# A change to a kernel

A Trainium2 kernel in raw Bass. Each change is traced through the code before it is run; then its result is given, and at the end why.

## The inputs

From the reference program:

~~~python
kernel_name = 'mk_adj_ffn_d1_adj_256_64fb1c'
~~~

The reference program's inputs, by name, type and shape:

~~~text
x: float32 [8, 2048, 256]
adj: int32 [8, 2048, 2048]
L0_gnn_W: float32 [512, 256]
L0_gnn_b: float32 [256]
L0_ffn_W_fx: float32 [512, 256]
L0_ffn_b_fx: float32 [512]
L0_ffn_W_x: float32 [512, 256]
L0_ffn_b_x: float32 [512]
L0_ffn_W_slice: float32 [64, 64]
L0_ffn_b_slice: float32 [64]
L0_ffn_temperature: float32 [1, 8, 1, 1]
L0_ffn_hy_in_w: float32 [1168, 512]
L0_ffn_hy_conv_w: float32 [640, 3]
L0_ffn_hy_conv_b: float32 [640]
L0_ffn_hy_dt_bias: float32 [8]
L0_ffn_hy_A_log: float32 [8]
L0_ffn_hy_D: float32 [8]
L0_ffn_hy_fcD_w: float32 [8, 512]
L0_ffn_hy_norm_w: float32 [512]
L0_ffn_hy_out_w: float32 [512, 512]
L0_ffn_out_w: float32 [256, 512]
L0_ffn_out_b: float32 [256]
~~~

## The kernel

This version passes the check below. Parts that the changes do not touch are left out, as marked.

~~~python
from contextlib import ExitStack
import concourse.bass as bass
from concourse import mybir
F32 = mybir.dt.float32
BF16 = mybir.dt.bfloat16
I32 = mybir.dt.int32
U32 = mybir.dt.uint32
ALU = mybir.AluOpType
ACT = mybir.ActivationFunctionType
AX_X = mybir.AxisListType.X
P = 128
B, N, C = 8, 2048, 256
H, HP, G = 8, 64, 64
DI = H * HP
NS = 64
CONV = DI + 2 * NS
K3 = 3
S = 25
TILES = N // P
PAIRS = TILES // 2
SEG = 8
NSEG = N // SEG
CAND = S + 1
TOP = 32
ROWS = N + 1
LN_EPS = 1e-5
BIG = 3.0e38
TOTAL = B * TILES
LAG = TILES + 4
def adj_ffn(nc, x, adj, gnn_w, gnn_b, wfx_t, b_fx, w_x, b_x, wslice_t, b_slice, temperature,
            in_w_t, conv_w, conv_b, dt_bias, a_log, d_skip, fcd_t, norm_w, hyout_t, out_w_t, out_b, out):
    x_rows = x.rearrange("b n c -> (b n) c")
    out_rows = out.rearrange("b n c -> (b n) c")
    adj_rows = adj.rearrange("b n m -> (b n) m")
    tables = [nc.dram_tensor(f"normed_table{j}", (ROWS, C), F32, kind="Internal").ap() for j in range(2)]
    x2_rows = nc.dram_tensor("x2_rows", (B * N, C), F32, kind="Internal").ap()
    turned = nc.dram_tensor("turned_weights", (B * N, DI), F32, kind="Internal").ap()
    with ExitStack() as ctx:
        def sb(name, shape, dt=F32):
            return ctx.enter_context(nc.sbuf_tensor("sb_" + name, shape, dt))
        def sem(name):
            return ctx.enter_context(nc.semaphore(name))
        bank = [ctx.enter_context(nc.psum_tensor(f"bank{i}", [P, 512], F32)) for i in range(8)]
# ... lines 44 to 76 left out
        w_out = sb("w_out", [P, 4, C])
# ... lines 78 to 144 left out
        ot_pair = sb("ot_pair", [P, 4, P])
        mix = sb("mix", [P, 4, C])
# ... lines 147 to 194 left out
        norm_used = sem("norm_used")
# ... lines 196 to 199 left out
        swcur_free = sem("swcur_free")
        final_psum = sem("final_psum")
        out_ready = sem("out_ready")
# ... lines 203 to 210 left out
        z_used = sem("z_used")
        scanned = sem("scanned")
        xs_copied = sem("xs_copied")
        mix2_psum = sem("mix2_psum")
        mix_half = sem("mix_half")
        sums_opened = sem("sums_opened")
        v3_ready = sem("v3_ready")
# ... lines 218 to 224 left out
        spread_copied = sem("spread_copied")
# ... lines 226 to 235 left out
        mix_psum = sem("mix_psum")
        mix_ready = sem("mix_ready")
        N_WEIGHTS = 20
        N_SLICE_LOADS = 7
        block = ctx.enter_context(nc.Block())
        def exists(m):
            return not isinstance(m, int) or 0 <= m < TOTAL
        def pairs(eng, b, start, pair, *flags):
            with eng.Fori(start, PAIRS - 2) as i:
                pair(b, i, 1, *flags)
            pair(b, PAIRS - 2, 2, *flags)
            pair(b, PAIRS - 1, 0, *flags)
        def over_batches(eng, pair):
            pair(0, 0, 1, False, False)
            pairs(eng, 0, 1, pair, False, False)
            for i in range(2):
                pair(1, i, 1, False, True)
            pairs(eng, 1, 2, pair, True, False)
            with eng.Fori(2, B - 1) as b:
                for i in range(2):
                    pair(b, i, 1, True, True)
                pairs(eng, b, 2, pair, True, False)
            for i in range(2):
                pair(B - 1, i, 0, True, True)
            with eng.Fori(2, PAIRS - 3) as i:
                pair(B - 1, i, 0, True, False)
            for i in range(PAIRS - 3, PAIRS):
                pair(B - 1, i, 0, True, False)
        def over_batches_by_table(eng, pair):
            pair(0, 0, 1, False, 0)
            pairs(eng, 0, 1, pair, False, 0)
            with eng.Fori(0, 2) as i:
                pair(1, i, 1, False, 1)
            pairs(eng, 1, 2, pair, True, 1)
            with eng.Fori(0, (B - 4) // 2) as j:
                for own in range(2):
                    pairs(eng, 2 * j + 2 + own, 0, pair, True, own)
            pairs(eng, B - 2, 0, pair, True, 0)
            with eng.Fori(0, PAIRS - 3) as i:
                pair(B - 1, i, 0, True, 1)
            for i in range(PAIRS - 3, PAIRS):
                pair(B - 1, i, 0, True, 1)
        def to_normalise(p, s, prepare):
            if prepare == 2:
                return [(slot, p + PAIRS + s) for slot in range(2)]
            return [(s, p + PAIRS)] if prepare else []
        @block.sync
        def _(sp):
# ... lines 284 to 329 left out
            ):
                sp.dma_start(dst, src).then_inc(weights_landed, 16)
            for m in range(1, 6):
                sp.wait_ge(adj_used, m)
                sp.dma_start(adj_t[:, :], adj_rows[m * P:(m + 1) * P, :]).then_inc(adj_landed, 16)
            def load_to_finish(m, s, loads):
                sp.wait_ge(swcur_free, m + 1)
                sp.wait_ge(swt_stored[s], 16 * loads + 16)
                sp.dma_start(sw_cur[:, s, :], turned[bass.ds(m * P, P), :]).then_inc(swcur_landed[s], 16)
                sp.wait_ge(out_ready, m + 1)
                sp.wait_ge(x2_stored[s], 16 * loads + 16)
                sp.dma_start(x2_back[:, s, :], x2_rows[bass.ds(m * P, P), :]).then_inc(x2_landed[s], 16)
            def store_finished(m, s):
                sp.wait_ge(out_ready, m + 3)
                sp.dma_start(out_rows[bass.ds(m * P, P), :], out_t[:, s, :]).then_inc(out_stored[s], 16)
            def pair(b, i, prepare, finish, own):
                p = b * PAIRS + i
                for s in range(2):
                    n = 2 * p + s
                    sp.wait_ge(xn_free, n + 1)
                    sp.wait_ge(table_stored[s], 16 * (p + 2))
                    sp.dma_start(xn_t[:, s, :], tables[own][bass.ds((2 * i + s) * P, P), :]).then_inc(xn_landed[s], 16)
                    if exists(n + 1):
                        sp.wait_ge(x_free, n + 1)
                        sp.dma_start(x_t[:, 1 - s, :], x_rows[bass.ds((n + 1) * P, P), :]
                                     ).then_inc(x_landed[1 - s], 16)
                    for slot, q in to_normalise(p, s, prepare):
                        sp.wait_ge(normed_ready, 2 * q + slot - 1)
                        sp.dma_start(ln_x[:, slot, :], x_rows[bass.ds((2 * q + slot) * P, P), :]
                                     ).then_inc(lnx_landed[slot], 16)
                    if finish:
                        load_to_finish(n - LAG, s, p - LAG // 2 + 1)
                    for slot, q in to_normalise(p, s, prepare):
                        row = (2 * i + s if prepare == 1 else 2 * (i + s) + slot) * P
                        sp.wait_ge(normed_ready, 2 * q + slot + 1)
                        sp.dma_start(tables[1 - own][bass.ds(row, P), :], ln_out[:, slot, :]
                                     ).then_inc(table_stored[slot], 16)
                    sp.wait_ge(x2_ready, n + 1)
                    sp.dma_start(x2_rows[bass.ds(n * P, P), :], x2[:, s, :]).then_inc(x2_stored[s], 16)
                    if finish:
                        store_finished(n - LAG, s)
                    if exists(n + 6):
                        sp.wait_ge(adj_used, n + 6)
                        sp.dma_start(adj_t[:, :], adj_rows[bass.ds((n + 6) * P, P), :]).then_inc(adj_landed, 16)
# ... lines 374 to 386 left out
            for s in range(2):
                sp.wait_ge(out_stored[s], 16 * (TOTAL // 2 + 1))
                sp.wait_ge(table_stored[s], 16 * (TOTAL // 2 + 1))
                sp.wait_ge(swt_stored[s], 16 * (TOTAL // 2 + 1))
                sp.wait_ge(x2_stored[s], 16 * (TOTAL // 2 + 1))
            sp.wait_ge(zero_rows_stored, 32)
        @block.gpsimd
        def _(pool):
            steps = [0]
            def stepped(ins):
                steps[0] += 1
                ins.then_inc(const_step, 1)
            def wait_steps():
                pool.wait_ge(const_step, steps[0])
            stepped(pool.memset(ident[:, :], 0.0))
            stepped(pool.memset(shift[:, :, :], 0.0))
# ... lines 403 to 418 left out
            def diagonal(view, base, pattern, fill=1.0):
                stepped(pool.affine_select(out=view, in_=view, compare_op=ALU.not_equal, fill=fill, base=base,
                                           pattern=pattern, channel_multiplier=1))
# ... lines 422 to 438 left out
            def pair(b, i, prepare, finish, own):
                p = b * PAIRS + i
                for s in range(2):
                    n = 2 * p + s
                    pool.wait_ge(table_stored[0], 16 * (PAIRS * (b + 1) + 1))
                    pool.wait_ge(table_stored[1], 16 * (PAIRS * (b + 1) + 1))
                    pool.wait_ge(gather_free, n + 1)
                    pool.wait_ge(indices_ready, n + 1)
                    pool.sem_inc(gathers_begun, 1)
                    for k in range(S):
                        pool.indirect_dma_start(
                            out=gathered[:, s, k * C:(k + 1) * C], out_offset=None, in_=tables[own],
                            in_offset=bass.IndirectOffsetOnAxis(ap=indices[:, s, k:k + 1], axis=0),
                        ).then_inc(rows_gathered[s], 16)
            over_batches_by_table(pool, pair)
        @block.vector
        def _(v):
            def ln1_stats(s, loads):
                v.wait_ge(lnx_landed[s], 16 * loads)
                v.bn_stats(stats1[:, s, :], ln_x[:, s, :])
                v.drain()
                v.bn_aggr(mv1[:, s, :], stats1[:, s, :]).then_inc(ln1_var_ready, 1)
            def make_keys(m):
                v.wait_ge(bits_psum, m + 1)
                v.scalar_tensor_tensor(out=keys[:, :], in0=bank[7][:, C:2 * C], scalar=0.0, in1=seg_base[:, :],
                                       op0=ALU.is_gt, op1=ALU.mult)
                v.drain()
                v.tensor_tensor(keys[:, :], keys[:, :], bank[7][:, C:2 * C], ALU.add).then_inc(keys_ready, 1)
            def top32(*jobs):
                for r in range(TOP // 8):
                    v.drain()
                    for best, values in jobs:
                        v.max(best[:, 8 * r:8 * r + 8], values)
                    if r < TOP // 8 - 1:
                        v.drain()
                        for best, values in jobs:
                            v.match_replace(values, best[:, 8 * r:8 * r + 8], values, 0.0)
# ... lines 476 to 492 left out
            def table_indices(s):
                v.tensor_scalar(indices[:, s, 0:S], first[:, 0:S], -1.0, float(N), ALU.mult, ALU.add
                                ).then_inc(indices_ready, 1)
            def maximum_floor(s):
                v.tensor_scalar(floor[:, s:s + 1], first[:, S:S + 1], 0.0, -BIG, ALU.is_gt, ALU.mult)
# ... lines 498 to 551 left out
            v.sem_inc(setup_done, 1)
            def finish_tile(m, s, q):
                v.wait_ge(x2_landed[s], 16 * (q + 1))
                v.wait_ge(out_stored[s], 16 * (q + 1))
                v.wait_ge(final_psum, m + 1)
                v.tensor_tensor(out_t[:, s, :], x2_back[:, s, :], bank[7][:, 0:C], ALU.add).then_inc(out_ready, 1)
            def head_maxima(m):
                v.wait_ge(logits_psum, m + 1)
                v.tensor_reduce(head_max[:, :], bank[5][:, :].rearrange("p (h g) -> p h g", h=H), AX_X, ALU.max)
                v.drain()
                v.tensor_scalar(head_neg[:, :], head_max[:, :], -1.0, None, ALU.mult).then_inc(max_ready, 1)
            def slice_weights(m):
                v.wait_ge(exp_ready, m + 1)
                v.reciprocal(head_rec[:, :], head_sum[:, :])
                v.drain()
                v.tensor_tensor(sw[:, :].rearrange("p (h g) -> p h g", h=H),
                                expo[:, :].rearrange("p (h g) -> p h g", h=H),
                                head_rec[:, :].unsqueeze(2).to_broadcast([P, H, G]), ALU.mult
                                ).then_inc(sw_ready, 1)
            def add_norm(m):
                v.wait_ge(norm_psum, m + 1)
                v.tensor_tensor(norm_sum[:, :], norm_sum[:, :], bank[6][:, 508:512], ALU.add).then_inc(norm_used, 1)
            def pair(b, i, prepare, finish, mixing):
                p = b * PAIRS + i
                for s in range(2):
                    n = 2 * p + s
                    v.wait_ge(rows_gathered[s], 16 * S * (p + 1))
                    if exists(n + 2):
                        table_indices(s)
                    v.tensor_reduce(agg[:, :], gathered[:, s, :].rearrange("p (k c) -> p c k", k=S), AX_X, ALU.max
                                    ).then_inc(gather_free, 1)
                    v.drain()
                    v.tensor_scalar(agg_f[:, :], agg[:, :], floor[:, s:s + 1], None, ALU.max).then_inc(agg_ready, 1)
                    if mixing:
                        mix_steps(b, i, s, 0)
                    if exists(n - 1):
                        head_maxima(n - 1)
                    for slot, q in to_normalise(p, s, prepare):
                        ln1_stats(slot, q + 1)
                    if exists(n + 4):
                        make_keys(n + 4)
                    if exists(n + 2):
                        maximum_floor(s)
                    if exists(n + 4):
                        top32(by_segment, by_column)
                    elif exists(n + 3):
                        top32(by_column)
                    if mixing:
                        mix_steps(b, i, s, 1)
                    if exists(n - 1):
                        slice_weights(n - 1)
                    v.wait_ge(x_landed[s], 16 * (p + 1))
                    v.wait_ge(x2_stored[s], 16 * (p + 1))
                    v.wait_ge(gnn_psum, n + 1)
                    v.scalar_tensor_tensor(out=x2[:, s, :], in0=bank[4][:, 0:C], scalar=0.0, in1=x_t[:, s, :],
                                           op0=ALU.max, op1=ALU.add).then_inc(x2_ready, 1)
                    v.drain()
                    v.bn_stats(stats2[:, :], x2[:, s, :]).then_inc(x_free, 1)
                    v.drain()
                    v.bn_aggr(mv2[:, :], stats2[:, :]).then_inc(ln2_var_ready, 1)
                    if exists(n + 4):
                        unpack_segments()
                    if finish and exists(n - LAG):
                        finish_tile(n - LAG, s, p - LAG // 2)
                    if exists(n - 1):
                        add_norm(n - 1)
                    if mixing:
                        mix_steps(b, i, s, 2)
            def copy_sums(done):
                v.drain()
                v.tensor_copy(snorm[:, :], norm_sum[:, :])
                v.drain()
                v.memset(norm_sum[:, :], 0.0)
                v.wait_ge(sums_psum, done)
                v.tensor_copy(tok_sum[:, 1, :], bank[1][:, :]).then_inc(sums_copied, 1)
            def slice_tokens(done):
                by_head = "p (h c) -> p h c"
                v.wait_ge(slices_psum, done)
                v.tensor_scalar(den[:, :], bank[6][0:G, 0:H], 1e-5, None, ALU.add)
                v.tensor_tensor(u[:, :].rearrange(by_head, h=H), bfx[:, :].rearrange(by_head, h=H),
                                bank[6][0:G, 0:H].unsqueeze(2).to_broadcast([G, H, HP]), ALU.mult)
                v.drain()
                v.reciprocal(rden[:, :], den[:, :])
                v.tensor_tensor(u[:, :], u[:, :], bank[2][0:G, :], ALU.add)
                v.drain()
                v.tensor_tensor(u[:, :].rearrange(by_head, h=H), u[:, :].rearrange(by_head, h=H),
                                rden[:, :].unsqueeze(2).to_broadcast([G, H, HP]), ALU.mult).then_inc(u_ready, 1)
            def conv_taps(done):
                v.wait_ge(v_psum, done)
                taps = conv_bc[:, :].rearrange("p (c k) -> p k c", k=K3)
                for k in range(K3):
                    v.tensor_tensor(v3[:, k, 0:DI], bank[2][0:G, :], taps[:, k, 0:DI], ALU.mult)
                    last = v.tensor_tensor(v3[:, k, DI:CONV], bank[6][0:G, 0:2 * NS], taps[:, k, DI:CONV], ALU.mult)
                last.then_inc(v3_ready, 1)
            def decays(done):
                v.wait_ge(softplus_parts, done)
                v.scalar_tensor_tensor(out=dt_v[:, :], in0=dt_y[:, :], scalar=0.0, in1=dt_l[:, :],
# ... lines 649 to 657 left out
                v.tensor_tensor(z_r, z_r, bank[2][0:G, :], ALU.mult).then_inc(z_used, 1)
            def conv_silu(done):
                v.wait_ge(conv_exp, done)
                v.tensor_scalar(xbc[:, :], xbc[:, :], 1.0, None, ALU.add)
                v.drain()
                v.reciprocal(xbc[:, :], xbc[:, :])
                v.drain()
                v.tensor_tensor(xbc[:, 0:DI], xbc[:, 0:DI], bank[2][:, :], ALU.mult)
                v.tensor_tensor(xbc[:, DI:CONV], xbc[:, DI:CONV], bank[6][:, 0:2 * NS], ALU.mult
                                ).then_inc(xbc_ready, 1)
            def scan_decays(done):
                v.wait_ge(spread_psum, done)
                v.tensor_tensor_scan(prod, bank[2][:, :], delta[:, :, :].rearrange("p h t -> p (h t)"),
                                     0.0, ALU.mult, ALU.add).then_inc(scanned, 1)
            def mixing_weights(done):
                prod3 = prod.rearrange("p (h t) -> p h t", h=H)
                dt_col = bank[6][:, 256:256 + H]
# ... lines 675 to 685 left out
            def gate(done):
# ... lines 687 to 694 left out
                v.drain()
                v.tensor_tensor_reduce(out=ysq, in0=yg, in1=yg, scale=1.0, scalar=0.0,
                                       op0=ALU.mult, op1=ALU.add, accum_out=ss[:, :]).then_inc(ss_ready, 1)
                v.wait_ge(rs_ready, done)
                v.tensor_scalar(yg, yg, rs[:, 1:2], None, ALU.mult).then_inc(yg_ready, 1)
            def pair_outputs(done):
                v.wait_ge(ot_psum, done)
                ot = bank[2][:, 0:4 * G].rearrange("p (m g) -> p m g", m=4)
                v.tensor_copy(ot_pair[0:G, :, 0:G], ot[0:G])
                v.tensor_copy(ot_pair[G:P, :, G:P], ot[G:P]).then_inc(ot_ready, 1)
            def keep_mix(done):
                v.wait_ge(mix2_psum, done)
                v.tensor_copy(mix[:, 2:4, :], bank[2][:, :].rearrange("p (m c) -> p m c", m=2)
                              ).then_inc(mix_ready, 1)
            steps = {(0, 2): (copy_sums,), (1, 0): (slice_tokens,), (1, 1): (conv_taps,), (1, 2): (decays,),
                     (2, 0): (conv_silu,), (2, 1): (scan_decays,), (2, 2): (mixing_weights,), (3, 0): (gate,),
                     (3, 1): (pair_outputs,), (3, 2): (keep_mix,)}
            def mix_steps(b, i, s, point):
                for step in steps.get((2 * i + s, point), ()):
                    step(b)
            over_batches(v, pair)
            head_maxima(TOTAL - 1)
            slice_weights(TOTAL - 1)
            add_norm(TOTAL - 1)
            for m in range(TOTAL - LAG, TOTAL - TILES):
                finish_tile(m, m % 2, m // 2)
            for at in sorted(steps):
                for step in steps[at]:
                    step(B)
            with v.Fori((TOTAL - TILES) // 2, TOTAL // 2) as q:
                for s in range(2):
                    finish_tile(2 * q + s, s, q)
        @block.scalar
        def _(act):
            def normalise(dst, src, mv, part, ready):
                nc.scalar.activation(part[:, 0:1], mv[:, 1:2], ACT.Ln, bias=eps_col[:, 0:1])
                nc.scalar.activation(part[:, 2:3], mv[:, 0:1], ACT.Copy, scale=-1.0)
                act.drain()
                nc.scalar.activation(part[:, 1:2], part[:, 0:1], ACT.Exp, scale=-0.5)
                act.drain()
                nc.scalar.activation(part[:, 3:4], part[:, 2:3], ACT.Identity, scale=part[:, 1:2])
                act.drain()
                nc.scalar.activation(dst, src, ACT.Identity, scale=part[:, 1:2], bias=part[:, 3:4]
                                     ).then_inc(ready, 1)
            def normalise1(m, s, q):
                act.wait_ge(table_stored[s], 16 * (q + 1))
                act.wait_ge(ln1_var_ready, m + 1)
                normalise(ln_out[:, s, :], ln_x[:, s, :], mv1[:, s, :], rstd1, normed_ready)
            def make_mask(m):
                act.wait_ge(adj_landed, 16 * (m + 1))
                if not isinstance(m, int) or m > 0:
                    act.wait_ge(bits_psum, m)
                nc.scalar.activation(mask[:, :], adj_t[:, :], ACT.Sign).then_inc(adj_used, 1)
                act.drain()
                nc.scalar.activation(mask[:, :], mask[:, :], ACT.Square).then_inc(masked, 1)
            def exponentials(m):
                act.wait_ge(max_ready, m + 1)
                for h in range(H):
                    cols = slice(h * G, (h + 1) * G)
                    last = nc.scalar.activation(expo[:, cols], bank[5][:, cols], ACT.Exp, bias=head_neg[:, h:h + 1],
                                                accum_out=head_sum[:, h:h + 1])
                last.then_inc(exp_ready, 1)
            def keep_turned(m, s, q):
                act.wait_ge(swt_stored[s], 16 * (q + 1))
                act.wait_ge(swt_psum, m + 1)
                nc.scalar.activation(swt_out[:, s, :], bank[3][:, :], ACT.Copy).then_inc(swt_kept, 1)
                act.wait_ge(swt_kept, m + 3)
                act.dma_start(turned[bass.ds(m * P, P), :], swt_out[:, s, :]).then_inc(swt_stored[s], 16)
# ... lines 763 to 772 left out
            def pair(b, i, prepare, finish, mixing):
                p = b * PAIRS + i
                for s in range(2):
                    n = 2 * p + s
                    if mixing:
                        mix_steps(b, i, s, 0)
                    if exists(n - 1):
                        exponentials(n - 1)
                    for slot, q in to_normalise(p, s, prepare):
                        normalise1(2 * q + slot, slot, q)
                    act.wait_ge(h_psum, n + 1)
                    nc.scalar.activation(h_t[:, :, :], bank[3][:, :].rearrange("p (m c) -> p m c", m=4), ACT.Copy
                                         ).then_inc(h_ready, 1)
                    if exists(n + 5):
                        make_mask(n + 5)
                    if mixing:
                        mix_steps(b, i, s, 1)
                    if exists(n - 1):
                        keep_turned(n - 1, 1 - s, p - 1 + s)
                    act.wait_ge(ln2_var_ready, n + 1)
                    normalise(xn2[:, s, :], x2[:, s, :], mv2, rstd2, xn2_ready)
                    act.wait_ge(xn2t_psum, n + 1)
                    nc.scalar.activation(xn2_t[:, :, :], bank[4][:, C:2 * C].rearrange("p (m c) -> p m c", m=2),
                                         ACT.Copy).then_inc(xn2t_ready, 1)
                    if mixing:
                        mix_steps(b, i, s, 2)
            def copy_sums(done):
                act.wait_ge(sums_psum, done)
                nc.scalar.activation(tok_sum[:, 0, :], bank[0][:, :], ACT.Copy).then_inc(sums_copied, 1)
            def copy_u(done):
                act.wait_ge(ut_psum, done)
                nc.scalar.activation(u_t[:, :, :], bank[6][:, 0:4 * G].rearrange("p (m g) -> p m g", m=4), ACT.Copy
                                     ).then_inc(ut_ready, 1)
            def softplus(done):
# ... lines 807 to 815 left out
                act.drain()
                nc.scalar.activation(dt_l[:, :], dt_a[:, :], ACT.Ln, bias=ones_col[0:G, 0:1]
                                     ).then_inc(softplus_parts, 1)
                act.wait_ge(log_decay_ready, done)
                nc.scalar.activation(decay[:, :], log_decay[:, :], ACT.Exp).then_inc(decay_ready, 1)
            def conv_exps(done):
                act.wait_ge(conv_psum, done)
                nc.scalar.activation(xbc[:, 0:DI], bank[2][:, :], ACT.Exp, scale=-1.0)
                nc.scalar.activation(xbc[:, DI:CONV], bank[6][:, 0:2 * NS], ACT.Exp, scale=-1.0
                                     ).then_inc(conv_exp, 1)
            def copy_bc(done):
                act.wait_ge(spread_psum, done)
                nc.scalar.activation(bc_t, bank[6][0:G, 0:2 * P], ACT.Copy).then_inc(spread_copied, 1)
            def copy_xs(done):
                act.wait_ge(gram_psum, done)
                nc.scalar.activation(xs_t[:, :, :], bank[2][:, 0:4 * G].rearrange("p (m g) -> p m g", m=4), ACT.Copy
                                     ).then_inc(xs_copied, 1)
            def root_mean_square(done):
                act.wait_ge(ss_ready, done)
                nc.scalar.activation(rs[:, 0:1], ss[:, :], ACT.Ln, scale=1.0 / DI, bias=eps_col[0:G, 0:1])
                act.drain()
                nc.scalar.activation(rs[:, 1:2], rs[:, 0:1], ACT.Exp, scale=-0.5).then_inc(rs_ready, 1)
            def copy_yg(done):
                act.wait_ge(ygt_psum, done)
                nc.scalar.activation(yg_t[:, :, :], bank[6][:, 0:4 * G].rearrange("p (m g) -> p m g", m=4), ACT.Copy
                                     ).then_inc(ygt_ready, 1)
            def keep_mix(done):
                act.wait_ge(mix_psum, done)
                nc.scalar.activation(mix[:, 0:2, :], bank[2][:, :].rearrange("p (m c) -> p m c", m=2), ACT.Copy
                                     ).then_inc(mix_half, 1)
            steps = {(0, 2): (copy_sums,), (1, 1): (copy_u,), (1, 2): (softplus,), (2, 0): (conv_exps,),
                     (2, 1): (copy_bc,), (2, 2): (copy_xs,), (3, 0): (root_mean_square,), (3, 1): (copy_yg,),
                     (3, 2): (keep_mix,)}
            def mix_steps(b, i, s, point):
                for step in steps.get((2 * i + s, point), ()):
                    step(b)
            over_batches(act, pair)
            exponentials(TOTAL - 1)
            keep_turned(TOTAL - 1, 1, TOTAL // 2 - 1)
            for at in sorted(steps):
                for step in steps[at]:
                    step(B)
        @block.tensor
        def _(pe):
            mm = nc.tensor.matmul
            def open_sums():
                for k in range(2):
                    mm(bank[k][:, :], zeros[0:1, 0:P], zeros[0:1, 0:1].to_broadcast([1, DI]), start=True, stop=False,
                       skip_group_check=True)
            def turn(bank_cols, source, size=P):
                return mm(bank_cols, source, ident[0:size, 0:size], start=True, stop=True)
            def finish_tile(m, s, loads, mixes):
                pe.wait_ge(mix_ready, mixes)
                pe.wait_ge(swcur_landed[s], 16 * loads)
                for k in range(4):
                    last = mm(bank[7][:, 0:C], sw_cur[:, s, k * P:(k + 1) * P], mix[:, k, :],
                              start=(k == 0), stop=False)
                last.then_inc(swcur_free, 1)
                mm(bank[7][:, 0:C], ones[:, :], bout[:, :], start=False, stop=True).then_inc(final_psum, 1)
            def pack_bits(m):
                pe.wait_ge(masked, m + 1)
                if not isinstance(m, int) or m > 0:
                    pe.wait_ge(keys_ready, m)
                columns = mask[:, :].rearrange("p (g e) -> p e g", e=SEG)
                for e in range(SEG):
                    last = mm(bank[7][:, C:2 * C], pack[:, e, :], columns[:, e, :], start=(e == 0), stop=(e == SEG - 1))
                last.then_inc(bits_psum, 1)
            def add_slices(m, s):
                pe.wait_ge(sw_ready, m + 1)
                for k in range(4):
                    last = nc.tensor.transpose(bank[3][:, k * P:(k + 1) * P], sw[:, k * P:(k + 1) * P], ident[:, :])
                last.then_inc(swt_psum, 1)
                pe.wait_ge(norm_used, m + 1)
                for k in range(4):
                    last = mm(bank[6][:, 508 + k:509 + k], sw[:, k * P:(k + 1) * P], ones_col[:, :],
                              start=True, stop=True)
                last.then_inc(norm_psum, 1)
                for k in range(2):
                    mm(bank[k][:, :], xn2[:, s, k * P:(k + 1) * P], sw[:, :], start=False, stop=False,
                       skip_group_check=True)
# ... lines 896 to 915 left out
            def pair(b, i, prepare, finish, mixing):
                p = b * PAIRS + i
                for s in range(2):
                    n = 2 * p + s
                    pe.wait_ge(swt_kept, n + 1)
                    pe.wait_ge(xn_landed[s], 16 * (p + 1))
                    for k in range(2):
                        last = nc.tensor.transpose(bank[3][:, k * P:(k + 1) * P], xn_t[:, s, k * P:(k + 1) * P],
                                                   ident[:, :])
                    last.then_inc(xn_free, 1)
                    if mixing:
                        mix_steps(b, i, s, 0)
                    pe.wait_ge(agg_ready, n + 1)
                    for k in range(2):
                        last = nc.tensor.transpose(bank[3][:, (2 + k) * P:(3 + k) * P], agg_f[:, k * P:(k + 1) * P],
                                                   ident[:, :])
                    last.then_inc(h_psum, 1)
                    pe.wait_ge(h_ready, n + 1)
                    for k in range(4):
                        mm(bank[4][:, 0:C], h_t[:, k, :], wg[:, k, :], start=(k == 0), stop=False)
                    mm(bank[4][:, 0:C], ones[:, :], wg_b[:, :], start=False, stop=True).then_inc(gnn_psum, 1)
                    if finish:
                        pe.wait_ge(out_ready, n - LAG + 2)
                    if exists(n + 5):
                        pack_bits(n + 5)
                    else:
                        pe.wait_ge(keys_ready, TOTAL)
                    if finish:
                        finish_tile(n - LAG, s, p - LAG // 2 + 1, b - 1 if mixing else b)
                    if mixing:
                        mix_steps(b, i, s, 1)
                    if exists(n - 1):
                        add_slices(n - 1, 1 - s)
                    pe.wait_ge(xn2_ready, n + 1)
                    for k in range(2):
                        last = nc.tensor.transpose(bank[4][:, C + k * P:C + (k + 1) * P],
                                                   xn2[:, s, k * P:(k + 1) * P], ident[:, :])
                    last.then_inc(xn2t_psum, 1)
                    pe.wait_ge(xn2t_ready, n + 1)
                    for k in range(2):
                        mm(bank[5][:, :], xn2_t[:, k, :], wlog[:, k, :], start=(k == 0), stop=False)
                    mm(bank[5][:, :], ones[:, :], blog[:, :], start=False, stop=True).then_inc(logits_psum, 1)
                    if mixing:
                        pe.wait_ge(norm_used, n + 1)
                        mix_steps(b, i, s, 2)
            def close_sums(done):
                for k in range(2):
                    last = mm(bank[k][:, :], zeros[0:1, 0:P], zeros[0:1, 0:1].to_broadcast([1, DI]), start=False,
                              stop=True, skip_group_check=True)
                last.then_inc(sums_psum, 1)
                pe.wait_ge(sums_copied, 2 * done)
                open_sums()
            def slice_tokens(done):
                for h in range(H):
                    cols = slice(h * HP, (h + 1) * HP)
                    for k in range(2):
                        mm(bank[2][0:G, cols], tok_sum[:, k, cols], wfx[:, k, cols], start=(k == 0), stop=(k == 1))
                for j in range(2):
                    last = mm(bank[6][0:G, 0:H].rearrange("p (m j) -> p j m", j=2)[:, j, :],
                              ident[:, j * G:(j + 1) * G], snorm[:, :], start=True, stop=True)
                last.then_inc(slices_psum, 1)
            def project_in(done):
                pe.wait_ge(u_ready, done)
                for k in range(4):
                    last = turn(bank[6][:, k * G:(k + 1) * G], u[:, k * P:(k + 1) * P], G)
                last.then_inc(ut_psum, 1)
                pe.wait_ge(ut_ready, done)
                for dst, c0, c1 in ((bank[2][0:G, :], DI, 2 * DI), (bank[6][0:G, 0:2 * NS], 2 * DI, DI + CONV)):
                    for k in range(4):
                        last = mm(dst, u_t[:, k, :], w_in[:, k, c0:c1], start=(k == 0), stop=(k == 3))
                last.then_inc(v_psum, 1)
            def project_gate(done):
                pe.wait_ge(v3_ready, done)
                for k in range(4):
                    mm(bank[6][0:G, P:P + G], w_dt[:, k, :], u_t[:, k, :], start=(k == 0), stop=(k == 3))
                for k in range(4):
                    last = mm(bank[2][0:G, :], u_t[:, k, :], w_in[:, k, 0:DI], start=(k == 0), stop=(k == 3))
                last.then_inc(zdt_psum, 1)
            def convolve(done):
                pe.wait_ge(z_used, done)
                for dst, c0, c1 in ((bank[2][:, :], 0, DI), (bank[6][:, 0:2 * NS], DI, CONV)):
                    for k in range(K3):
                        mm(dst, shift[:, k, :], v3[:, k, c0:c1], start=(k == 0), stop=False)
                    last = mm(dst, ones[:, :], convb[:, c0:c1], start=False, stop=True)
                last.then_inc(conv_psum, 1)
            def spread(done):
                pe.wait_ge(decay_ready, done)
                pe.wait_ge(xbc_ready, done)
                for h in range(H):
                    mm(bank[2][:, h * G:(h + 1) * G], head_sel[:, h, :], decay[:, :], start=True, stop=True)
                mm(bank[6][:, 256:256 + H], dt_blocks[:, :], head_of_row[:, :], start=True, stop=True)
                for j in range(2):
                    last = turn(bank[6][0:G, j * P:(j + 1) * P], xbc[:, DI + j * NS:DI + (j + 1) * NS])
                last.then_inc(spread_psum, 1)
                pe.wait_ge(spread_copied, done)
            def correlate(done):
                pe.wait_ge(scanned, done)
                for k in range(4):
                    turn(bank[2][:, k * G:(k + 1) * G], xbc[0:G, k * P:(k + 1) * P], G)
                mm(bank[6][:, 264:264 + P], bc_t[:, 0:P], bc_t[:, P:2 * P], start=True, stop=True
                   ).then_inc(gram_psum, 1)
            def outputs(done):
                pe.wait_ge(xs_copied, done)
                pe.wait_ge(wmix_ready, done)
                for k in range(4):
                    mm(bank[6][0:G, 400:400 + H], xs_t[:, k, :], fcd[:, k, :], start=(k == 0), stop=False)
                mm(bank[6][0:G, 400:400 + H], ones[0:1, 0:G], dskip[:, :], start=False, stop=True)
                for h in range(H):
                    last = mm(bank[2][0:G, h * HP:(h + 1) * HP], w_mix[:, h, :], xbc[:, h * HP:(h + 1) * HP],
                              start=True, stop=True)
                last.then_inc(y_psum, 1)
            def project_out(done):
                pe.wait_ge(yg_ready, done)
                for k in range(4):
                    last = turn(bank[6][:, k * G:(k + 1) * G], yg[:, k * P:(k + 1) * P], G)
                last.then_inc(ygt_psum, 1)
                pe.wait_ge(ygt_ready, done)
                for m in range(4):
                    for k in range(4):
                        last = mm(bank[2][:, m * G:(m + 1) * G], w_hyout[:, k, m * P:(m + 1) * P], yg_t[:, k, :],
                                  start=(k == 0), stop=(k == 3))
                last.then_inc(ot_psum, 1)
            def make_mix(done):
                pe.wait_ge(ot_ready, done)
                for half in range(2):
                    if half == 1:
                        pe.wait_ge(mix_half, done)
                    for m in range(2 * half, 2 * half + 2):
                        last = mm(bank[2][:, (m % 2) * C:(m % 2 + 1) * C], ot_pair[:, m, :], w_out[:, m, :],
                                  start=True, stop=True)
                    last.then_inc((mix_psum, mix2_psum)[half], 1)
            steps = {(0, 2): (close_sums,), (1, 0): (slice_tokens,), (1, 1): (project_in,), (1, 2): (project_gate,),
                     (2, 0): (convolve,), (2, 1): (spread,), (2, 2): (correlate,), (3, 0): (outputs,),
                     (3, 1): (project_out,), (3, 2): (make_mix,)}
            def mix_steps(b, i, s, point):
                for step in steps.get((2 * i + s, point), ()):
                    step(b)
            over_batches(pe, pair)
            add_slices(TOTAL - 1, 1)
            for m in range(TOTAL - LAG, TOTAL - TILES):
                pe.wait_ge(out_ready, m + 2)
                finish_tile(m, m % 2, m // 2 + 1, B - 1)
            for at in sorted(steps):
                for step in steps[at]:
                    step(B)
            with pe.Fori((TOTAL - TILES) // 2, TOTAL // 2) as q:
                for s in range(2):
                    pe.wait_ge(out_ready, 2 * q + s + 2)
                    finish_tile(2 * q + s, s, q + 1, B)
def kernel(x, adj, L0_gnn_W, L0_gnn_b, L0_ffn_W_fx, L0_ffn_b_fx, L0_ffn_W_x, L0_ffn_b_x, L0_ffn_W_slice,
           L0_ffn_b_slice, L0_ffn_temperature, L0_ffn_hy_in_w, L0_ffn_hy_conv_w, L0_ffn_hy_conv_b,
# ... lines 1067 to 1085 left out
    for name, array in arrays.items():
        inputs[f"in_{name}"] = np.ascontiguousarray(array)
        args[name] = nc.dram_tensor(f"in_{name}", array.shape, mybir.dt.from_np(array.dtype),
                                    kind="ExternalInput").ap()
    args["out"] = nc.dram_tensor("out_x", (B, N, C), F32, kind="ExternalOutput").ap()
# ... lines 1091 to 1094 left out
~~~

## The check

Each version is built for the chip and then run in the instruction-level simulator with its race detector on. The run must end, and the outputs must be finite and agree with the reference within bounds. A version can fail by a data race, a semaphore race, a deadlock, NaN or inf, wrong values, a read of memory that it has not written, or a refusal by the build. The simulator fills memory that was never written with NaN and refuses most reads of bytes that still belong to an earlier tile.

## Change 1, to the kernel above

~~~diff
--- before.py
+++ after.py
@@ -26,7 +26,8 @@
 LN_EPS = 1e-5
 BIG = 3.0e38
 TOTAL = B * TILES
-LAG = TILES + 4
+MIX_PAIRS = 5
+LAG = TILES + 2 * MIX_PAIRS
 def adj_ffn(nc, x, adj, gnn_w, gnn_b, wfx_t, b_fx, w_x, b_x, wslice_t, b_slice, temperature,
             in_w_t, conv_w, conv_b, dt_bias, a_log, d_skip, fcd_t, norm_w, hyout_t, out_w_t, out_b, out):
     x_rows = x.rearrange("b n c -> (b n) c")
@@ -211,7 +212,7 @@
         z_used = sem("z_used")
         scanned = sem("scanned")
         xs_copied = sem("xs_copied")
-        mix2_psum = sem("mix2_psum")
+        mix3_psum = sem("mix3_psum")
         mix_half = sem("mix_half")
         sums_opened = sem("sums_opened")
         v3_ready = sem("v3_ready")
@@ -241,32 +242,31 @@
         def exists(m):
             return not isinstance(m, int) or 0 <= m < TOTAL
         def pairs(eng, b, start, pair, *flags):
-            with eng.Fori(start, PAIRS - 2) as i:
-                pair(b, i, 1, *flags)
+            if start < PAIRS - 3:
+                with eng.Fori(start, PAIRS - 2) as i:
+                    pair(b, i, 1, *flags)
+            else:
+                pair(b, start, 1, *flags)
             pair(b, PAIRS - 2, 2, *flags)
             pair(b, PAIRS - 1, 0, *flags)
         def over_batches(eng, pair):
             pair(0, 0, 1, False, False)
             pairs(eng, 0, 1, pair, False, False)
-            for i in range(2):
+            for i in range(MIX_PAIRS):
                 pair(1, i, 1, False, True)
-            pairs(eng, 1, 2, pair, True, False)
+            pairs(eng, 1, MIX_PAIRS, pair, True, False)
             with eng.Fori(2, B - 1) as b:
-                for i in range(2):
+                for i in range(MIX_PAIRS):
                     pair(b, i, 1, True, True)
-                pairs(eng, b, 2, pair, True, False)
-            for i in range(2):
-                pair(B - 1, i, 0, True, True)
-            with eng.Fori(2, PAIRS - 3) as i:
-                pair(B - 1, i, 0, True, False)
-            for i in range(PAIRS - 3, PAIRS):
-                pair(B - 1, i, 0, True, False)
+                pairs(eng, b, MIX_PAIRS, pair, True, False)
+            for i in range(PAIRS):
+                pair(B - 1, i, 0, True, i < MIX_PAIRS)
         def over_batches_by_table(eng, pair):
             pair(0, 0, 1, False, 0)
             pairs(eng, 0, 1, pair, False, 0)
-            with eng.Fori(0, 2) as i:
+            with eng.Fori(0, MIX_PAIRS) as i:
                 pair(1, i, 1, False, 1)
-            pairs(eng, 1, 2, pair, True, 1)
+            pairs(eng, 1, MIX_PAIRS, pair, True, 1)
             with eng.Fori(0, (B - 4) // 2) as j:
                 for own in range(2):
                     pairs(eng, 2 * j + 2 + own, 0, pair, True, own)
@@ -695,6 +695,7 @@
                 v.drain()
                 v.tensor_tensor_reduce(out=ysq, in0=yg, in1=yg, scale=1.0, scalar=0.0,
                                        op0=ALU.mult, op1=ALU.add, accum_out=ss[:, :]).then_inc(ss_ready, 1)
+            def divide_by_root(done):
                 v.wait_ge(rs_ready, done)
                 v.tensor_scalar(yg, yg, rs[:, 1:2], None, ALU.mult).then_inc(yg_ready, 1)
             def pair_outputs(done):
@@ -703,12 +704,13 @@
                 v.tensor_copy(ot_pair[0:G, :, 0:G], ot[0:G])
                 v.tensor_copy(ot_pair[G:P, :, G:P], ot[G:P]).then_inc(ot_ready, 1)
             def keep_mix(done):
-                v.wait_ge(mix2_psum, done)
-                v.tensor_copy(mix[:, 2:4, :], bank[2][:, :].rearrange("p (m c) -> p m c", m=2)
-                              ).then_inc(mix_ready, 1)
-            steps = {(0, 2): (copy_sums,), (1, 0): (slice_tokens,), (1, 1): (conv_taps,), (1, 2): (decays,),
-                     (2, 0): (conv_silu,), (2, 1): (scan_decays,), (2, 2): (mixing_weights,), (3, 0): (gate,),
-                     (3, 1): (pair_outputs,), (3, 2): (keep_mix,)}
+                v.wait_ge(mix_psum, done)
+                v.tensor_copy(mix[:, 2, :], bank[6][:, 0:C])
+                v.wait_ge(mix3_psum, done)
+                v.tensor_copy(mix[:, 3, :], bank[2][:, 0:C]).then_inc(mix_ready, 1)
+            steps = {(1, 0): (copy_sums,), (1, 2): (slice_tokens,), (2, 2): (conv_taps,), (4, 0): (decays,),
+                     (5, 0): (conv_silu,), (5, 2): (scan_decays,), (6, 1): (mixing_weights,), (7, 0): (gate,),
+                     (7, 1): (divide_by_root,), (8, 1): (pair_outputs,), (9, 2): (keep_mix,)}
             def mix_steps(b, i, s, point):
                 for step in steps.get((2 * i + s, point), ()):
                     step(b)
@@ -716,11 +718,12 @@
             head_maxima(TOTAL - 1)
             slice_weights(TOTAL - 1)
             add_norm(TOTAL - 1)
-            for m in range(TOTAL - LAG, TOTAL - TILES):
-                finish_tile(m, m % 2, m // 2)
-            for at in sorted(steps):
-                for step in steps[at]:
-                    step(B)
+            for i in range(MIX_PAIRS):
+                for s in range(2):
+                    mix_steps(B, i, s, 0)
+                    mix_steps(B, i, s, 1)
+                    finish_tile(TOTAL - LAG + 2 * i + s, s, (TOTAL - LAG) // 2 + i)
+                    mix_steps(B, i, s, 2)
             with v.Fori((TOTAL - TILES) // 2, TOTAL // 2) as q:
                 for s in range(2):
                     finish_tile(2 * q + s, s, q)
@@ -794,7 +797,8 @@
                     act.wait_ge(xn2t_psum, n + 1)
                     nc.scalar.activation(xn2_t[:, :, :], bank[4][:, C:2 * C].rearrange("p (m c) -> p m c", m=2),
                                          ACT.Copy).then_inc(xn2t_ready, 1)
-                    if mixing:
+                    if mixing and (2 * i + s, 2) in steps:
+                        act.wait_ge(norm_used, n + 1)
                         mix_steps(b, i, s, 2)
             def copy_sums(done):
                 act.wait_ge(sums_psum, done)
@@ -816,6 +820,7 @@
                 act.drain()
                 nc.scalar.activation(dt_l[:, :], dt_a[:, :], ACT.Ln, bias=ones_col[0:G, 0:1]
                                      ).then_inc(softplus_parts, 1)
+            def exp_decays(done):
                 act.wait_ge(log_decay_ready, done)
                 nc.scalar.activation(decay[:, :], log_decay[:, :], ACT.Exp).then_inc(decay_ready, 1)
             def conv_exps(done):
@@ -843,15 +848,16 @@
                 act.wait_ge(mix_psum, done)
                 nc.scalar.activation(mix[:, 0:2, :], bank[2][:, :].rearrange("p (m c) -> p m c", m=2), ACT.Copy
                                      ).then_inc(mix_half, 1)
-            steps = {(0, 2): (copy_sums,), (1, 1): (copy_u,), (1, 2): (softplus,), (2, 0): (conv_exps,),
-                     (2, 1): (copy_bc,), (2, 2): (copy_xs,), (3, 0): (root_mean_square,), (3, 1): (copy_yg,),
-                     (3, 2): (keep_mix,)}
+            steps = {(1, 0): (copy_sums,), (2, 0): (copy_u,), (3, 2): (softplus,), (4, 2): (exp_decays, conv_exps),
+                     (5, 2): (copy_bc,), (6, 1): (copy_xs,), (7, 0): (root_mean_square,), (7, 2): (copy_yg,),
+                     (9, 2): (keep_mix,)}
             def mix_steps(b, i, s, point):
                 for step in steps.get((2 * i + s, point), ()):
                     step(b)
             over_batches(act, pair)
             exponentials(TOTAL - 1)
             keep_turned(TOTAL - 1, 1, TOTAL // 2 - 1)
+            act.wait_ge(norm_used, TOTAL + 1)
             for at in sorted(steps):
                 for step in steps[at]:
                     step(B)
@@ -923,7 +929,8 @@
                         last = nc.tensor.transpose(bank[3][:, k * P:(k + 1) * P], xn_t[:, s, k * P:(k + 1) * P],
                                                    ident[:, :])
                     last.then_inc(xn_free, 1)
-                    if mixing:
+                    if mixing and (2 * i + s, 0) in steps:
+                        pe.wait_ge(norm_used, n)
                         mix_steps(b, i, s, 0)
                     pe.wait_ge(agg_ready, n + 1)
                     for k in range(2):
@@ -955,7 +962,7 @@
                     for k in range(2):
                         mm(bank[5][:, :], xn2_t[:, k, :], wlog[:, k, :], start=(k == 0), stop=False)
                     mm(bank[5][:, :], ones[:, :], blog[:, :], start=False, stop=True).then_inc(logits_psum, 1)
-                    if mixing:
+                    if mixing and (2 * i + s, 2) in steps:
                         pe.wait_ge(norm_used, n + 1)
                         mix_steps(b, i, s, 2)
             def close_sums(done):
@@ -963,9 +970,9 @@
                     last = mm(bank[k][:, :], zeros[0:1, 0:P], zeros[0:1, 0:1].to_broadcast([1, DI]), start=False,
                               stop=True, skip_group_check=True)
                 last.then_inc(sums_psum, 1)
+            def slice_tokens(done):
                 pe.wait_ge(sums_copied, 2 * done)
                 open_sums()
-            def slice_tokens(done):
                 for h in range(H):
                     cols = slice(h * HP, (h + 1) * HP)
                     for k in range(2):
@@ -974,11 +981,12 @@
                     last = mm(bank[6][0:G, 0:H].rearrange("p (m j) -> p j m", j=2)[:, j, :],
                               ident[:, j * G:(j + 1) * G], snorm[:, :], start=True, stop=True)
                 last.then_inc(slices_psum, 1)
-            def project_in(done):
+            def turn_tokens(done):
                 pe.wait_ge(u_ready, done)
                 for k in range(4):
                     last = turn(bank[6][:, k * G:(k + 1) * G], u[:, k * P:(k + 1) * P], G)
                 last.then_inc(ut_psum, 1)
+            def project_xbc(done):
                 pe.wait_ge(ut_ready, done)
                 for dst, c0, c1 in ((bank[2][0:G, :], DI, 2 * DI), (bank[6][0:G, 0:2 * NS], 2 * DI, DI + CONV)):
                     for k in range(4):
@@ -1007,9 +1015,9 @@
                 for j in range(2):
                     last = turn(bank[6][0:G, j * P:(j + 1) * P], xbc[:, DI + j * NS:DI + (j + 1) * NS])
                 last.then_inc(spread_psum, 1)
-                pe.wait_ge(spread_copied, done)
             def correlate(done):
                 pe.wait_ge(scanned, done)
+                pe.wait_ge(spread_copied, done)
                 for k in range(4):
                     turn(bank[2][:, k * G:(k + 1) * G], xbc[0:G, k * P:(k + 1) * P], G)
                 mm(bank[6][:, 264:264 + P], bc_t[:, 0:P], bc_t[:, P:2 * P], start=True, stop=True
@@ -1024,11 +1032,12 @@
                     last = mm(bank[2][0:G, h * HP:(h + 1) * HP], w_mix[:, h, :], xbc[:, h * HP:(h + 1) * HP],
                               start=True, stop=True)
                 last.then_inc(y_psum, 1)
-            def project_out(done):
+            def turn_outputs(done):
                 pe.wait_ge(yg_ready, done)
                 for k in range(4):
                     last = turn(bank[6][:, k * G:(k + 1) * G], yg[:, k * P:(k + 1) * P], G)
                 last.then_inc(ygt_psum, 1)
+            def project_out(done):
                 pe.wait_ge(ygt_ready, done)
                 for m in range(4):
                     for k in range(4):
@@ -1037,27 +1046,30 @@
                 last.then_inc(ot_psum, 1)
             def make_mix(done):
                 pe.wait_ge(ot_ready, done)
-                for half in range(2):
-                    if half == 1:
-                        pe.wait_ge(mix_half, done)
-                    for m in range(2 * half, 2 * half + 2):
-                        last = mm(bank[2][:, (m % 2) * C:(m % 2 + 1) * C], ot_pair[:, m, :], w_out[:, m, :],
-                                  start=True, stop=True)
-                    last.then_inc((mix_psum, mix2_psum)[half], 1)
-            steps = {(0, 2): (close_sums,), (1, 0): (slice_tokens,), (1, 1): (project_in,), (1, 2): (project_gate,),
-                     (2, 0): (convolve,), (2, 1): (spread,), (2, 2): (correlate,), (3, 0): (outputs,),
-                     (3, 1): (project_out,), (3, 2): (make_mix,)}
+                for m in range(3):
+                    dst = bank[2][:, m * C:(m + 1) * C] if m < 2 else bank[6][:, 0:C]
+                    last = mm(dst, ot_pair[:, m, :], w_out[:, m, :], start=True, stop=True)
+                last.then_inc(mix_psum, 1)
+            def end_mix(done):
+                pe.wait_ge(mix_half, done)
+                mm(bank[2][:, 0:C], ot_pair[:, 3, :], w_out[:, 3, :], start=True, stop=True).then_inc(mix3_psum, 1)
+            steps = {(0, 2): (close_sums,), (1, 1): (slice_tokens,), (2, 0): (turn_tokens,), (2, 1): (project_xbc,),
+                     (3, 0): (project_gate,), (4, 1): (convolve,), (5, 1): (spread,), (6, 0): (correlate,),
+                     (6, 2): (outputs,), (7, 1): (turn_outputs,), (8, 0): (project_out,), (9, 0): (make_mix,),
+                     (9, 2): (end_mix,)}
             def mix_steps(b, i, s, point):
                 for step in steps.get((2 * i + s, point), ()):
                     step(b)
             over_batches(pe, pair)
             add_slices(TOTAL - 1, 1)
-            for m in range(TOTAL - LAG, TOTAL - TILES):
-                pe.wait_ge(out_ready, m + 2)
-                finish_tile(m, m % 2, m // 2 + 1, B - 1)
-            for at in sorted(steps):
-                for step in steps[at]:
-                    step(B)
+            pe.wait_ge(norm_used, TOTAL + 1)
+            for i in range(MIX_PAIRS):
+                for s in range(2):
+                    mix_steps(B, i, s, 0)
+                    mix_steps(B, i, s, 1)
+                    pe.wait_ge(out_ready, TOTAL - LAG + 2 * i + s + 2)
+                    finish_tile(TOTAL - LAG + 2 * i + s, s, (TOTAL - LAG) // 2 + i + 1, B - 1)
+                    mix_steps(B, i, s, 2)
             with pe.Fori((TOTAL - TILES) // 2, TOTAL // 2) as q:
                 for s in range(2):
                     pe.wait_ge(out_ready, 2 * q + s + 2)
~~~

### Trace

1. Hunks. `MIX_PAIRS = 5`, so `LAG` goes from 20 to 26. `mix2_psum` becomes `mix3_psum`. `pairs` gains a branch for start 5. Both batch loops mix on pairs 0..4. Vector: `divide_by_root` split off, `keep_mix` reads bank[6] and bank[2], new `steps`, tail interleaved. Scalar: `norm_used` waits, `exp_decays` split off, new `steps`. Tensor: `norm_used` wait at point 0; `sums_copied` and `open_sums` moved into `slice_tokens`; splits; `spread_copied` wait moved; `make_mix` writes bank[6]; `end_mix` added; new `steps` and tail.

2. Loops. PAIRS = 8. Start 5 is not below 5, so `pairs` emits pairs 5, 6, 7; all eight pairs run. Finishing begins at batch 1, pair 5: n = 26, tile 0. Trip n finishes tile n-26; batch b, tile t<10 finishes a tile of batch b-2 and waits `mix_ready >= b-1`; t>=10 waits b, raised at (9,2). The counts match. The SP tail (lines 374 to 386) is left out.

3. `norm_used` offset. `add_slices(m)` waits m+1 before `add_norm(m)` can run, and the passing point-2 wait n+1 follows `add_norm(n-1)`; so the count after `add_norm(j)` is j+2, one initial increment being in unprinted setup. The new point-0 wait n means `add_norm(n-2)`, from trip n-1. TOTAL+1 means `add_norm(127)`. All are reachable.

4. Sum banks 0 and 1. `close_sums` stays at (0,2). `open_sums` now comes at (1,1), on TensorE just ahead of `add_slices` in trip 1, after `sums_copied >= 2*done`. No accumulation falls between close and reopen. VectorE `copy_sums` at (1,0) follows `add_norm` of trip 0 and precedes that of trip 1, so `snorm` still holds one batch. `sums_psum` comes at the end of TensorE trip 0 and needs nothing from trip 1.

5. Bank[6] is shared between mixing and the norm columns 508:512. The Trainium skill, PSUM — Partial Sum Buffer, states that two engines on one bank and quadrant at once collide even at disjoint columns, reads included, and that matmuls complete in program order. In trip n TensorE writes the norm after point 1, VectorE reads it before its point 2. Each mixing access is tested against that.
- `slice_tokens` TensorE (1,1): earlier `add_norm` covered by the (0,2) wait. VectorE reads at (1,2), after `add_norm`, hence after the norm matmuls. The next write, `turn_tokens` (2,0), waits `u_ready`.
- `copy_u` ScalarE (2,0): `project_xbc` (2,1) waits `ut_ready` ahead of `add_slices`; `turn_tokens` had waited `norm_used`.
- `conv_taps` (2,2) follows `add_norm`; `project_gate` (3,0) waits `v3_ready`.
- `softplus` (3,2) has `act.wait_ge(norm_used, n + 1)`. `decays` (4,0) waits `softplus_parts`, `convolve` (4,1) waits `z_used` ahead of trip 4's norm matmuls. The middle lines of both are left out.
- `conv_exps` (4,2) waits `norm_used`; `conv_silu` (5,0) waits `conv_exp`; `spread` (5,1) waits `xbc_ready` ahead of `add_slices`.
- `copy_bc` (5,2) waits `norm_used`; `correlate` (6,0) waits `scanned` and `spread_copied`.

6. `mixing_weights` at VectorE (6,1) takes `dt_col = bank[6][:, 256:256 + H]`, written by `spread` at (5,1). Do the values survive? The norm matmuls with `start=True` clear written-bits only, and `correlate` writes 264:392, so the data stands. Is the read ordered against trip 6's norm matmuls? `add_slices(n-1)` opens with `pe.wait_ge(sw_ready, m + 1)`, raised by `slice_weights(n-1)`, which VectorE issues after point 1 and after a `v.drain()`. That wait closes it. Against `correlate`, the wait lies in lines 675 to 685, left out. `copy_xs` (6,1) reads bank[2]; `outputs` (6,2) waits `xs_copied` and `wmix_ready`.

7. `gate` (7,0) reads results of `outputs`; its first lines are left out. `turn_outputs` (7,1) waits `yg_ready` from `divide_by_root` (7,1), which waits `rs_ready` from ScalarE (7,0), which waits `ss_ready`. A cycle? VectorE reaches `gate` after `agg_ready` with no TensorE trip-7 dependence; `y_psum` came at (6,2). `head_maxima(n-1)` follows `gate`, and ScalarE `exponentials` follows `root_mean_square`. TensorE before point 1 waits `h_ready` (ScalarE, after `exponentials` and `normalise1`, both fed before VectorE point 1), `out_ready` for tile n-27, and `keys_ready >= n+5` from `make_keys(n+4)`, also before point 1. No cycle forms.

8. `copy_yg` (7,2) waits `norm_used`; the turned data at 0:256 is untouched by the norm. `project_out` (8,0) waits `ygt_ready`, so trip 8's norm matmuls follow that read. ScalarE reaches (7,2) after `xn2t_psum` of trip 7, which is reachable. `pair_outputs` (8,1) waits `ot_psum`, raised at the start of TensorE trip 8.

9. `make_mix` (9,0) waits `norm_used >= n` and `ot_ready`, writes bank[2] 0:512 and bank[6] 0:256, [128, 256] fp32, inside one bank. VectorE reads bank[6] at (9,2), after `add_norm(n-1)`, which waited `norm_psum`. Do trip 10's norm matmuls overlap that read? They wait `sw_ready` from trip 10's `slice_weights`, behind several drains. Closed by that wait. ScalarE reads bank[2] at (9,2); `end_mix` waits `mix_half`; VectorE then waits `mix3_psum`. `mix_ready` covers slots 0:2 through `mix_half` and `mix3_psum`.

10. Overwriting `mix`. The last reader of the old `mix` is TensorE `finish_tile` in trip 9, which precedes `add_slices`. In the passing code `mix_psum` followed that read; now `mix_psum` is raised at (9,0), before it. ScalarE `keep_mix` waits `norm_used >= n+1`: `add_norm(n-1)` follows `norm_psum`, raised by matmuls after `finish_tile`. VectorE `keep_mix` follows its own `finish_tile`, which waits `final_psum`. Closed in the main loop.

11. The tail, B = 8. TensorE runs points 0 and 1, then `finish_tile(102+2i+s)` with `mix_ready >= 7`, then point 2. For i = 4, s = 1: `make_mix(8)` raises `mix_psum` to 8, then TensorE waits `out_ready >= 113` and reads `mix[:, k, :]`, k = 0..3, for tile 111. VectorE calls `finish_tile(111)` before `keep_mix`, so slots 2 and 3 are ordered by `final_psum`. ScalarE's tail is `act.wait_ge(norm_used, TOTAL + 1)` once, then all steps in sorted order. That wait is met before the tail starts, since no `add_slices` runs there. Its `keep_mix(8)` waits only `mix_psum >= 8` and writes `mix[:, 0:2, :]`. Nothing ties that write to the matmuls of tile 111, which are issued after `mix_psum` rises and behind further waits on `out_ready` and `swcur_landed`. Write and read of `mix[:, 0:2, :]` are unordered; if the write lands first, tile 111 uses batch 7's mix.

12. Other tail steps. Without norm matmuls, the bank[6] chains of steps 5 to 9 hold by their own waits. VectorE `finish_tile` comes after point 1, as TensorE's does; at (7,1) `divide_by_root` precedes it, so `turn_outputs` does not block on it. `end_mix` follows `finish_tile(111)` and waits `mix_half`, which is reachable.

13. Weighing. The main loop closes on every printed access, and no wait cycle appears. The missing order in step 11 exists on every schedule, between ScalarE's write of `mix[:, 0:2, :]` and TensorE's read for tile 111. Wrong values in that tile are a consequence that depends on timing. An earlier fault in unprinted lines cannot be assessed. The forecast is a data race on `mix` in the tail.

Verdict before the run: it fails with a data race (chance of passing: 5 in 100).

### Result

The version failed with a data race.

~~~text
RaceCondition: Single-core race (core 0)
READ(sb_mix) without proper synchronization with prior op WRITE(sb_mix) which is Activation instruction #3209, but this READ is only synchronized with Activation instructions through #3208.
Prior Instruction I-12847 : ACT Activation wait:S[mix_psum]>=8 out=[dt.float32@sb_mix_set:[[1024, 128], [1, 512]]] in=[dt.float32@bank2_set:[[512, 128], [1, 512]], 0, 1, 0] func=ActivationFunctionType.Copy  update:S[mix_half]++1
Current Instruction I-16333 :  PE Matmult wait:S[swcur_landed1]>=896 out=[dt.float32@bank7_set:[[512, 128], [1, 256]]] in=[dt.float32@sb_mix_set:[[1024, 128], [1, 256]], dt.float32@sb_sw_cur_set+512:[[1024, 128], [1, 128]]] start_tensor_calc=True stop_tensor_calc=False tile_size=(128, 128) tile_position=(0, 0) 
~~~

## Trying a fix

Step 11 found this: I-12847 is ScalarE's tail `keep_mix(8)`, waiting only `mix_psum` >= 8, and I-16333 is TensorE's read of `mix` for tile 111 (`swcur_landed1` >= 896). The repair must hold that write until tile 111's matmuls end. `final_psum`, already trusted by VectorE, shows that at 112, `TOTAL - TILES`.

~~~diff
--- before.py
+++ after.py
@@ -860,4 +860,6 @@
             act.wait_ge(norm_used, TOTAL + 1)
             for at in sorted(steps):
+                if at == (9, 2):
+                    act.wait_ge(final_psum, TOTAL - TILES)
                 for step in steps[at]:
                     step(B)
~~~

Tile m raises `final_psum` to m + 1 after its four reads of `mix`, so 112 puts ScalarE's write behind tile 111. The risk is a deadlock, but TensorE and VectorE finish tile 111 before `end_mix` and VectorE's `keep_mix`, and neither needs ScalarE's last step first. All increments come from TensorE in order, so the wait brings no semaphore race. A fault hidden in later code or unprinted lines remains possible, though the printed tail shows none. Chance of passing: 91 in 100.

The patched version passed the check.

The run confirms that 112 on `final_psum` orders ScalarE's write behind tile 111 and that no deadlock follows; the patched version was not run on a chip. The patch cures the fault. It gives up only the unordered overlap, and waits for the `bout` matmul as well. That the count starts at zero rests on unprinted setup, though VectorE's `m + 1` wait implies it. `TILES * (done - 1)` inside `keep_mix` would be another place.

## Why change 1 failed

The rule, from the code and the message: overwriting a buffer whose last reader is on another engine must be ordered behind that reader's completion, by a wait on that reader or by one that can be met only after it. The original kernel issued every tail `finish_tile` that reads the old `mix` ahead of `make_mix`, so `mix_psum` implied those reads; in the new main loop `norm_used >= n + 1` does.

The Trainium skill, Trainium Architecture — The Big Picture, states that engines run in parallel, ordered only by semaphores, so on a chip tile 111 could read the last batch's values in `mix[:, 0:2, :]` (not run); slots 2 and 3 stay behind `final_psum`.

The trace in hindsight. Step 11 decided it: it named the unordered write and read. Step 1 overstates in saying that both batch loops mix: `over_batches_by_table` has no mixing flag, and its hunk only moves the start of finishing in batch 1 to pair 5. Step 3 inferred the initial `norm_used` increment from unprinted setup; step 2 left the SP tail open; steps 5, 6 and 7 rested partly on the left-out lines of `softplus`, `decays`, `mixing_weights` and `gate`. The patched version differs from the failing one only by the `final_psum` wait, so in the simulator those lines showed no further fault, which settles step 13's doubt about unprinted lines for the check, not for the chip.

To carry over. When pipeline steps are moved so that a producer's semaphore rises before the old buffer's last read, name the wait that now orders overwrite after read, and check it separately in the epilogue, where a per-trip wait that served in the main loop may already be met.
